# A change to a kernel

A Trainium2 kernel in Tile for eight cores. Each change is traced through the code before it is run; then its result is given, and at the end why.

## The inputs

From the reference program:

~~~python
kernel_name = 'mk_macaron_d1_jaxref_r2_dce682'
~~~

The reference program's inputs, by name, type and shape, before any split over the cores:

~~~text
L0_attn_x: bfloat16 [2, 2048, 2048]
L0_attn_A_log: bfloat16 [2048, 16]
L0_attn_D: bfloat16 [2048]
L0_attn_x_proj_w: bfloat16 [96, 2048]
L0_attn_dt_proj_w: bfloat16 [2048, 64]
L0_attn_dt_proj_b: bfloat16 [2048]
L0_ffn_W_res: bfloat16 [16, 2048]
L0_ffn_W_pre: bfloat16 [4, 2048]
L0_ffn_W_post: bfloat16 [4, 2048]
L0_ffn_H_res_base: bfloat16 [4, 4]
L0_ffn_H_pre_base: bfloat16 [4]
L0_ffn_H_post_base: bfloat16 [4]
L0_ffn_gate: bfloat16 [1]
L0_ffn_W_branch: bfloat16 [512, 512]
~~~

## The kernel

This version passes the check below.

~~~python
from concourse import mybir
import concourse.bass as bass
from concourse.masks import make_identity
from concourse.libnrt import PhysicalAddress
from concourse.replica_groups import logical_to_physical_core_id
from concourse.kernels.custom_comms.operand import get_peer_info
ALU = mybir.AluOpType
AF = mybir.ActivationFunctionType
AX = mybir.AxisListType
bf = mybir.dt.bfloat16
f32 = mybir.dt.float32
GROUPS = [list(range(8))]
NCH = 4
TC = 512
EPS_LN = 1e-5
EPS_RMS = 1.1920929e-07
def input_shard_spec():
    q = ("core_b", "hbm")
    return {
        "L0_attn_A_log": (q, None),
        "L0_attn_D": (q,),
        "L0_attn_dt_proj_w": (q, None),
        "L0_attn_dt_proj_b": (q,),
    }
def kernel(tc, ins, outs):
    nc = tc.nc
    out = outs[0]
    x = ins["L0_attn_x"]
    pid = nc.sync.partition_id()
    from contextlib import ExitStack
    with ExitStack() as st:
        cst = st.enter_context(tc.sbuf_pool(name="cst", bufs=1))
        P1 = st.enter_context(tc.sbuf_pool(name="p1", bufs=1))
        P2 = st.enter_context(tc.sbuf_pool(name="p2", bufs=2))
        SM = st.enter_context(tc.sbuf_pool(name="sm", bufs=6))
        AT = st.enter_context(ExitStack())
        PA = AT.enter_context(tc.sbuf_pool(name="pa", bufs=1))
        PA2 = AT.enter_context(tc.sbuf_pool(name="pa2", bufs=2))
        PB = st.enter_context(tc.psum_pool(name="pb", bufs=2))
        PY = st.enter_context(tc.psum_pool(name="py", bufs=1))
        PM = st.enter_context(tc.psum_pool(name="pm", bufs=2))
        nc.scalar.preload_act_table_set("natural_log_exp_and_others")
        X = [P1.tile([128, 2048], bf, name=f"x{c}") for c in range(NCH)]
        def load_x(c):
            for b in range(2):
                nc.sync.dma_start(out=X[c][b * 64:(b + 1) * 64, :], in_=x[b, bass.ds(pid * 64 + c * TC, 64), :])
        load_x(0)
        idt = cst.tile([128, 128], bf, name="idt")
        make_identity(nc, idt[:])
        eps_ln = cst.tile([128, 1], f32, name="epsln")
        nc.vector.memset(eps_ln[:], EPS_LN)
        eps_rms = cst.tile([128, 1], f32, name="epsrms")
        nc.vector.memset(eps_rms[:], EPS_RMS)
        gate = cst.tile([128, 1], bf, name="gate")
        nc.sync.dma_start(out=gate[:], in_=ins["L0_ffn_gate"][:].partition_broadcast(128))
        base = cst.tile([128, 24], bf, name="base")
        nc.sync.dma_start(out=base[:, 0:16], in_=ins["L0_ffn_H_res_base"][:, :].flatten().partition_broadcast(128))
        nc.sync.dma_start(out=base[:, 16:20], in_=ins["L0_ffn_H_pre_base"][:].partition_broadcast(128))
        nc.sync.dma_start(out=base[:, 20:24], in_=ins["L0_ffn_H_post_base"][:].partition_broadcast(128))
        wcat = PA.tile([24, 2048], bf, name="wcat", tag="h", bufs=6)
        nc.sync.dma_start(out=wcat[0:16, :], in_=ins["L0_ffn_W_res"][:, :])
        nc.sync.dma_start(out=wcat[16:20, :], in_=ins["L0_ffn_W_pre"][:, :])
        nc.sync.dma_start(out=wcat[20:24, :], in_=ins["L0_ffn_W_post"][:, :])
        for c in range(1, NCH):
            load_x(c)
        xpw = PA.tile([96, 2048], bf, name="xpw", tag="h", bufs=6)
        nc.sync.dma_start(out=xpw[:], in_=ins["L0_attn_x_proj_w"][:, :])
        wb = cst.tile([128, 4, 512], bf, name="wb")
        nc.sync.dma_start(out=wb[:], in_=ins["L0_ffn_W_branch"][:, :].rearrange("(k p) n -> p k n", p=128))
        dtw = cst.tile([128, 4, 64], bf, name="dtw")
        nc.sync.dma_start(out=dtw[:], in_=ins["L0_attn_dt_proj_w"][:, :].rearrange("(j p) r -> p j r", p=128))
        alog = cst.tile([128, 4, 16], bf, name="alog")
        nc.sync.dma_start(out=alog[:], in_=ins["L0_attn_A_log"][:, :].rearrange("(j p) n -> p j n", p=128))
        dtb_b = cst.tile([128, 4], bf, name="dtb_b")
        nc.sync.dma_start(out=dtb_b[:], in_=ins["L0_attn_dt_proj_b"][:].rearrange("(j p) -> p j", p=128))
        dsk_b = cst.tile([128, 4], bf, name="dsk_b")
        nc.sync.dma_start(out=dsk_b[:], in_=ins["L0_attn_D"][:].rearrange("(j p) -> p j", p=128))
        gh = cst.tile([128, 1], f32, name="gh")
        gp = cst.tile([128, 1], f32, name="gp")
        gm = cst.tile([128, 1], f32, name="gm")
        nc.scalar.activation(gp[:], gate[:], AF.Abs)
        nc.scalar.activation(gp[:], gp[:], AF.Exp, scale=-1.0)
        nc.vector.tensor_scalar(gp[:], gp[:], 1.0, None, ALU.add)
        nc.vector.reciprocal(gp[:], gp[:])
        nc.vector.tensor_scalar(gm[:], gate[:], 0.0, None, ALU.is_ge)
        nc.vector.tensor_scalar(gh[:], gm[:], 1.0, -0.5, ALU.mult, ALU.add)
        nc.vector.tensor_scalar(gp[:], gp[:], -0.5, None, ALU.add)
        nc.vector.tensor_tensor(gh[:], gh[:], gp[:], ALU.mult)
        nc.vector.tensor_scalar(gh[:], gh[:], 0.25, None, ALU.add)
        g1 = cst.tile([128, 1], f32, name="g1")
        nc.vector.tensor_scalar(g1[:], gh[:], -1.0, 0.5, ALU.mult, ALU.add)
        eye = cst.tile([128, 16], f32, name="eye")
        nc.vector.memset(eye[:], 0.0)
        for i in range(4):
            nc.vector.tensor_copy(eye[:, i * 5:i * 5 + 1], g1[:])
        wT = cst.tile([128, 16, 24], bf, name="wT")
        xpT = cst.tile([128, 16, 96], bf, name="xpwT")
        dwT = cst.tile([64, 4, 128], bf, name="dwT")
        for k0 in range(0, 16, 8):
            ps = PM.tile([128, 8, 128], bf, name="pm")
            for k in range(8):
                nc.tensor.transpose(ps[:, k, 0:24], wcat[:, (k0 + k) * 128:(k0 + k + 1) * 128], idt[0:24, 0:24])
            nc.vector.tensor_copy(wT[:, k0:k0 + 8, :], ps[:, :, 0:24])
        diagD = cst.tile([128, 4, 128], bf, name="diagD")
        Aneg = cst.tile([128, 4, 16], f32, name="Aneg")
        def diag(dst, src, n):
            nc.gpsimd.affine_select(dst, src.unsqueeze(2).broadcast_to([128, n, 128]), pattern=[[0, n], [-1, 128]],
                                    compare_op=ALU.is_equal, fill=0.0, base=0, channel_multiplier=1)
        def setup_attn():
            for k0 in range(0, 16, 8):
                ps = PM.tile([128, 8, 128], bf, name="pm")
                for k in range(8):
                    nc.tensor.transpose(ps[:, k, 0:96], xpw[:, (k0 + k) * 128:(k0 + k + 1) * 128], idt[0:96, 0:96])
                nc.scalar.copy(xpT[:, k0:k0 + 8, :], ps[:, :, 0:96])
            ps = PM.tile([128, 8, 128], bf, name="pm")
            for j in range(4):
                nc.tensor.transpose(ps[0:64, j, :], dtw[:, j, :], idt[:])
            nc.scalar.copy(dwT[:], ps[0:64, 0:4, :])
            diag(diagD[:], dsk_b[:], 4)
            nc.scalar.activation(Aneg[:].rearrange("p a b -> p (a b)"), alog[:].rearrange("p a b -> p (a b)"), AF.Exp)
            nc.gpsimd.tensor_scalar(Aneg[:], Aneg[:], -1.0, None, ALU.mult)
        debt = {"act": 0.0, "pool": 0.0, "pe": 0.0}
        class Meter:
            def __init__(self, eng, key, fixed, rate):
                self.eng, self.key, self.fixed, self.rate = eng, key, fixed, rate
            def __getattr__(self, name):
                f = getattr(self.eng, name)
                def call(out, *args, **kw):
                    n = 1
                    for k in out.shape[1:]:
                        n *= k
                    debt[self.key] += self.fixed + self.rate * n
                    return f(out, *args, **kw)
                return call
        S = Meter(nc.scalar, "act", 0.06, 0.00095)
        G = Meter(nc.gpsimd, "pool", 0.1, 0.0021)
        T = Meter(nc.tensor, "pe", 0.0, 0.0005)
        def layernorm(xt, xn, r2, sums=None):
            lv = SM.tile([128, 1], f32, name="lv")
            rs = SM.tile([128, 1], f32, name="rs")
            nm = SM.tile([128, 1], f32, name="nm")
            if sums is None:
                bs = SM.tile([128, 4, 6], f32, name="bs")
                for k in range(4):
                    nc.vector.bn_stats(bs[:, k, :], xt[:, k * 512:(k + 1) * 512])
                    yield
                mv = SM.tile([128, 2], f32, name="mv")
                nc.vector.bn_aggr(mv[:], bs[:].rearrange("p a b -> p (a b)"))
                mean, var = mv[:, 0:1], mv[:, 1:2]
                yield
            else:
                ng = SM.tile([128, 1], f32, name="ng")
                ss = SM.tile([128, 1], f32, name="ss")
                vr = SM.tile([128, 1], f32, name="vr")
                sj = SM.tile([128, 4], f32, name="sj")
                S.activation(sj[:], sums[:], AF.Identity, scale=-1.0 / 2048, accum_out=ng[:])
                yield
                S.activation(xn[:], xt[:], AF.Square, bias=ng[:], accum_out=ss[:])
                yield
                S.activation(vr[:], ss[:], AF.Identity, scale=1.0 / 2048)
                var = vr[:]
            S.activation(lv[:], var, AF.Ln, bias=eps_ln[:])
            S.activation(rs[:], lv[:], AF.Exp, scale=-0.5)
            if r2 is not None:
                w = SM.tile([128, 1], f32, name="w")
                S.activation(w[:], lv[:], AF.Exp, scale=-1.0)
                S.activation(w[:], var, AF.Ln, bias=eps_rms[:], scale=w[:])
                S.activation(r2[:], w[:], AF.Exp, scale=-0.5)
            yield
            if sums is None:
                nc.vector.tensor_scalar(nm[:], mean, rs[:], -1.0, ALU.mult, ALU.mult)
                yield
                nc.vector.tensor_scalar(xn[:, 0:1024], xt[:, 0:1024], mean, rs[:], ALU.subtract, ALU.mult)
                S.activation(xn[:, 1024:2048], xt[:, 1024:2048], AF.Identity, bias=nm[:], scale=rs[:])
            else:
                S.activation(nm[:], ng[:], AF.Identity, scale=rs[:])
                S.activation(xn[:], xt[:], AF.Identity, bias=nm[:], scale=rs[:])
        def transpose_half(xn, h):
            ps = PM.tile([128, 8, 128], bf, name="pm")
            for k in range(8):
                T.transpose(ps[:, k, :], xn[:, (h * 8 + k) * 128:(h * 8 + k + 1) * 128], idt[:])
            return ps
        def ffn_pre(xt, xn, Z, i, mid=False, sums=None):
            r2 = SM.tile([128, 1], f32, name="r2")
            yield from layernorm(xt, xn, r2, sums)
            yield from wait(3)
            xT = PA.tile([128, 16, 128], bf, name="xT")
            for h in range(2):
                ps = transpose_half(xn, h)
                yield
                (S.copy if h or mid else nc.vector.tensor_copy)(xT[:, h * 8:(h + 1) * 8, :], ps[:])
                yield
            lg = PM.tile([128, 24], f32, name="pm")
            for k in range(16):
                T.matmul(lg[:], xT[:, k, :], wT[:, k, :], start=(k == 0), stop=(k == 15))
            yield
            nc.vector.scalar_tensor_tensor(Z[:, i, :], lg[:], r2[:], base[:], ALU.mult, ALU.add)
            yield
        def bc(ap, n):
            return ap.unsqueeze(2).broadcast_to([ap.shape[0], ap.shape[1], n])
        def rowv(t, T):
            return t[:].rearrange("p a (i j) -> p (a i) j", j=4)
        def colv(t, T):
            return t[:].rearrange("p a (i j) -> p a j i", j=4)
        def chain(Z, coefR, coefP, T, tag):
            v = nc.vector
            G = T * 4
            L = P1.tile([128, T, 16], f32, name=f"L{tag}")
            W = P1.tile([128, T, 16], f32, name=f"W{tag}")
            r = P1.tile([128, G], f32, name=f"r{tag}")
            cc = P1.tile([128, G], f32, name=f"c{tag}")
            s = P1.tile([128, G], f32, name=f"s{tag}")
            Sx = P1.tile([128, T, 8], f32, name=f"Sx{tag}")
            sm = P1.tile([128, T * 2], f32, name=f"smx{tag}")
            Sg = Sx[:].rearrange("p a (b n) -> p a b n", n=4)
            smb = sm[:].rearrange("p (a b) -> p a b", b=2)
            smB = smb.unsqueeze(3).broadcast_to([128, T, 2, 4])
            Zs = Z[:, :, 16:24].rearrange("p a (b n) -> p a b n", n=4)
            v.tensor_scalar(L[:], Z[:, :, 0:16], 10.0, None, ALU.mult)
            v.tensor_reduce(smb, Zs, AX.X, ALU.max)
            yield
            v.tensor_reduce(s[:], rowv(L, T), AX.X, ALU.max)
            v.tensor_tensor(Sg, Zs, smB, ALU.subtract)
            yield
            v.tensor_tensor(rowv(L, T), rowv(L, T), bc(s[:], 4), ALU.subtract)
            nc.scalar.activation(Sx[:], Sx[:], AF.Exp)
            yield
            nc.scalar.activation(W[:], L[:], AF.Exp)
            v.tensor_reduce(smb, Sg, AX.X, ALU.add)
            yield
            v.tensor_reduce(s[:], rowv(W, T), AX.X, ALU.add)
            v.reciprocal(sm[:], sm[:])
            yield
            nc.scalar.activation(s[:], s[:], AF.Ln)
            v.tensor_tensor(Sg, Sg, smB, ALU.mult)
            yield
            v.tensor_tensor(rowv(L, T), rowv(L, T), bc(s[:], 4), ALU.subtract)
            v.tensor_scalar(coefP[:, :, 0:4], Sx[:, :, 0:4], 1.0, None, ALU.mult)
            v.tensor_scalar(coefP[:, :, 4:8], Sx[:, :, 4:8], 0.5, None, ALU.mult)
            yield
            s4 = s[:].rearrange("p (a j) -> p a j", j=4)
            cb = cc[:].rearrange("p (a j) -> p a j", j=4)
            rb = r[:].rearrange("p (a j) -> p a j", j=4)
            def bcol(t3):
                return t3.unsqueeze(2).broadcast_to([128, T, 4, 4])
            def brow(t3):
                return t3.unsqueeze(2).broadcast_to([128, T, 4, 4])
            def m4(t):
                return t[:].rearrange("p a (i j) -> p a i j", j=4)
            v.tensor_reduce(s4, colv(L, T), AX.X, ALU.max)
            yield
            v.tensor_tensor(m4(L), m4(L), bcol(s4), ALU.subtract)
            yield
            nc.scalar.activation(W[:], L[:], AF.Exp)
            yield
            v.tensor_reduce(s4, colv(W, T), AX.X, ALU.add)
            yield
            nc.scalar.activation(s[:], s[:], AF.Ln)
            yield
            v.tensor_tensor(m4(L), m4(L), bcol(s4), ALU.subtract)
            yield
            FL = -42.0
            A = P1.tile([128, T, 16], f32, name=f"A{tag}")
            Lc = P1.tile([128, T, 16], f32, name=f"Lc{tag}")
            G = P1.tile([128, T, 16], f32, name=f"G{tag}")
            RR = P1.tile([128, T, 16], f32, name=f"RR{tag}")
            CR = P1.tile([128, T, 16], f32, name=f"CR{tag}")
            CE = P1.tile([128, T, 16], f32, name=f"CE{tag}")
            RE = P1.tile([128, T, 16], f32, name=f"RE{tag}")
            def fl(t):
                return t[:].rearrange("p a k -> p (a k)")
            def swap(t):
                return t[:].rearrange("p a (j i) -> p a i j", i=4)
            v.memset(RR[:], 0.0)
            v.memset(CR[:], 0.0)
            for it in range(49):
                if it == 0 or it == 25:
                    if it:
                        nc.scalar.activation(rb, m4(RE)[:, :, 0, :], AF.Ln)
                        nc.scalar.activation(cb, m4(CE)[:, :, 0, :], AF.Ln)
                        yield
                        v.tensor_tensor(rb, rb, m4(Lc)[:, :, :, 3], ALU.subtract)
                        v.tensor_tensor(cb, cb, m4(A)[:, :, 3, :], ALU.subtract)
                        yield
                        v.tensor_tensor(rowv(L, T), rowv(L, T), bc(r[:], 4), ALU.add)
                        yield
                        v.tensor_tensor(m4(L), m4(L), bcol(cb), ALU.add)
                        yield
                    v.tensor_scalar(Lc[:], L[:], FL, None, ALU.max)
                    yield
                    v.tensor_tensor(m4(A), m4(Lc), m4(Lc)[:, :, :, 3:4].broadcast_to([128, T, 4, 4]), ALU.subtract)
                    yield
                    v.tensor_tensor(m4(G), m4(A), m4(A)[:, :, 3:4, :].broadcast_to([128, T, 4, 4]), ALU.subtract)
                    nc.scalar.activation(m4(CE), m4(A)[:, :, 3:4, :].broadcast_to([128, T, 4, 4]), AF.Exp)
                    yield
                    v.tensor_tensor(m4(RR)[:, :, :, 1:4], m4(G)[:, :, :, 0:3], m4(G)[:, :, :, 1:4], ALU.subtract)
                    v.tensor_tensor(swap(CR)[:, :, 1:4, :], m4(G)[:, :, 0:3, :], m4(G)[:, :, 1:4, :], ALU.subtract)
                    yield
                    nc.scalar.activation(m4(RR)[:, :, :, 1:4], m4(RR)[:, :, :, 1:4], AF.Exp)
                    nc.scalar.activation(m4(CR)[:, :, :, 1:4], m4(CR)[:, :, :, 1:4], AF.Exp)
                    yield
                v.tensor_tensor_scan(fl(W), fl(RR), fl(CE), 0.0, ALU.mult, ALU.add)
                yield
                if T > 1:
                    v.reciprocal(rb, m4(W)[:, :, :, 3])
                    yield
                    v.tensor_copy(m4(RE), bcol(rb))
                else:
                    v.reciprocal(m4(RE), bcol(m4(W)[:, :, :, 3]))
                yield
                v.tensor_tensor_scan(fl(W), fl(CR), fl(RE), 0.0, ALU.mult, ALU.add)
                yield
                if T > 1:
                    v.reciprocal(cb, m4(W)[:, :, :, 3])
                    yield
                    v.tensor_copy(m4(CE), bcol(cb))
                else:
                    v.reciprocal(m4(CE), bcol(m4(W)[:, :, :, 3]))
                yield
            nc.scalar.activation(G[:], G[:], AF.Exp)
            v.tensor_tensor(m4(W), swap(RE), m4(CE), ALU.mult)
            yield
            v.tensor_tensor(W[:], W[:], G[:], ALU.mult)
            yield
            for a in range(T):
                v.scalar_tensor_tensor(coefR[:, a, :], W[:, a, :], gh[:], eye[:], ALU.mult, ALU.add)
            yield
        def together(*gens):
            gens = list(gens)
            while gens:
                for g in list(gens):
                    if next(g, gens) is gens:
                        gens.remove(g)
        def urgent(gen):
            while True:
                with tc.high_priority():
                    if next(gen, gen) is gen:
                        return
                yield
        YBR = {}
        def ffn_branch(k, xn, cp):
            dpre = P1.tile([128, 4, 128], bf, name="dpre")
            diag(dpre[:], cp[:, 0:4], 4)
            dpost = P1.tile([128, 4, 128], bf, name=f"dpost{k[1]}")
            diag(dpost[:], cp[:, 4:8], 4)
            pp = PM.tile([128, 4, 128], f32, name="pm")
            for cb in range(4):
                for n in range(4):
                    nc.tensor.matmul(pp[:, cb, :], xn[:, n * 512 + cb * 128:n * 512 + (cb + 1) * 128], dpre[:, n, :],
                                     start=(n == 0), stop=(n == 3))
            xp = P1.tile([128, 4, 128], bf, name="xpre")
            nc.scalar.copy(xp[:], pp[:])
            py = PM.tile([128, 512], f32, name="pm")
            for cb in range(4):
                nc.tensor.matmul(py[:], xp[:, cb, :], wb[:, cb, :], start=(cb == 0), stop=(cb == 3))
            y = P1.tile([128, 512], bf, name=f"ybr{k[1]}")
            nc.scalar.copy(y[:], py[:])
            YBR[k] = (dpost, y)
        def wait(n):
            for _ in range(n):
                yield
        def ffn_mix(k, xt, xn, cr, xo, sums=None):
            dpost, y = YBR[k]
            dgr = []
            for s in range(4):
                d = P2.tile([128, 4, 128], bf, name="dgr", bufs=4)
                diag(d[:], cr[:, s * 4:s * 4 + 4], 4)
                debt["pool"] += 0.6
                dgr.append(d)
            yield from wait(5)
            for s in range(4):
                po = PM.tile([128, 512], f32, name="pm")
                T.matmul(po[:], idt[:], xt[:, s * 512:(s + 1) * 512], start=True, stop=False)
                T.matmul(po[:], dpost[:, s, :], y[:], start=False, stop=False)
                for j in range(4):
                    T.matmul(po[:], dgr[s][:, j, :], xn[:, j * 512:(j + 1) * 512], start=False, stop=(j == 3))
                yield
                S.activation(xo[:, s * 512:(s + 1) * 512], po[:], AF.Identity,
                                     accum_out=None if sums is None else sums[:, s:s + 1])
                yield
        ASRC = [PA.tile([128, 8, 5, 64], bf, name=f"asrc{i}") for i in range(2)]
        zero = PA.tile([128, 2048], bf, name="zero", tag="h", bufs=6)
        nc.gpsimd.memset(zero[:], 0.0)
        for i in range(2):
            nc.gpsimd.memset(ASRC[i][96:128, :, 4, :], 0.0)
        REC, YSRC, YDST = [None] * NCH, [None] * NCH, [None] * NCH
        def attn_send(c, x1, mid, sums=None):
            xn = XN[c]
            yield from layernorm(x1, xn, None, sums)
            yield from wait(3)
            src = ASRC[c % 2]
            for h in range(2):
                ps = transpose_half(xn, h)
                yield
                for b in range(2):
                    (S.copy if b or mid else nc.vector.tensor_copy)(
                        src[:, b * 4 + h * 2:b * 4 + h * 2 + 2, 0:4, :],
                        ps[:].rearrange("p (q j) (b t) -> p q j b t", j=4, b=2)[:, :, :, b, :])
                yield
            px = PM.tile([96, 2, 64], f32, name="pm")
            for k in range(16):
                q, j = k // 4, k % 4
                T.matmul(px[:], xpT[:, k, :],
                                 src[:].rearrange("p (b q) j t -> p b q j t", b=2)[:, :, q, j, :], start=(k == 0), stop=(k == 15))
            yield
            for b in range(2):
                (S.copy if b or mid else nc.vector.tensor_copy)(
                    src[0:96, b * 4:b * 4 + 4, 4, :], px[:, b, :].unsqueeze(1).broadcast_to([96, 4, 64]))
            yield
            while c >= 2 and (c - 2, 3) not in PYT:
                yield
            rec = PA2.tile([128, 8, 5, 64], bf, name="arec")
            with tc.collective(replica_groups=GROUPS, shared_outs=[rec[:]], sems=1) as cc:
                (sem,) = cc.sems
                inc = cc.remote_dma_broadcast_einops(
                    rec[:].rearrange("p r j t -> p r (j t)"), src[:].rearrange("p r j t -> p r (j t)"),
                    remote_sem=sem, rearrange="R p S f -> S p R f")
                cc.wait_inc(sem, inc, acquire=[rec[:]])
            REC[c] = rec
            yield
        carry = cst.tile([128, 4, 16], bf, name="carry")
        CUR, PREP = {}, [None] * NCH
        GDONE = [0] * NCH
        DG = [nc.dram_tensor(f"dg{g}", [128 * 2049], bf) for g in range(4)]
        for g in range(4):
            nc.sync.dma_start(out=DG[g][0:128 * 2048].rearrange("(a e) -> a e", a=128), in_=zero[:])
            nc.sync.dma_start(out=DG[g][128 * 2048:128 * 2049].rearrange("(a e) -> a e", a=1), in_=zero[0:1, 0:128])
        def refill(c, g, Bt, cd):
            cb = PA.tile([128, 4, TC], bf, name=f"Cb{g}")
            nc.sync.dma_start(out=cb[:].rearrange("p n t -> p (n t)"),
                              in_=cd[4 * g:4 * g + 4, :].flatten().partition_broadcast(128))
            d = PA.tile([128, 4, 4, 128], bf, name=f"dgB{g}")
            if c == 0 and g == 0:
                diag(d[:].rearrange("p a n t -> p (a n) t"), Bt[:, g, :], 16)
            else:
                dg = DG[g]
                with nc.allow_non_contiguous_dma("diagonal"):
                    nc.sync.dma_start(
                        out=dg[:].rearrange("(a e) -> a e", e=2049)[:, 0:2048].rearrange("a (k b) -> a k b", b=128)[:, :, 0:1],
                        in_=Bt[:, g, :].unsqueeze(2))
                nc.sync.dma_start(out=d[:].rearrange("p a n t -> p (a n t)"),
                                  in_=dg[0:128 * 2048].rearrange("(a e) -> a e", a=128))
            cw = None
            if c:
                cw = PA.tile([128, 4, 4], bf, name=f"cw{g}")
                nc.gpsimd.tensor_tensor(cw[:], carry[:, :, g * 4:g * 4 + 4], A0[c][:, :, g * 4:g * 4 + 4], ALU.mult)
            CUR[c, g] = (cb, d, cw)
        def prep(c):
            rec = REC[c]
            cd = nc.dram_tensor(f"cd{c}", [16, TC], bf)
            nc.sync.dma_start(out=cd[:, :].rearrange("n (r t) -> n r t", r=8), in_=rec[80:96, :, 4, :])
            Bt = PA2.tile([128, 4, 16], bf, name="Bt")
            pt = PM.tile([128, 4, 96], bf, name="pm")
            for tb in range(4):
                for u in range(2):
                    nc.tensor.transpose(pt[u * 64:(u + 1) * 64, tb, :], rec[0:96, 2 * tb + u, 4, :], idt[0:96, 0:96])
            yield
            S.copy(Bt[:].rearrange("p g (b n) -> p g b n", n=4), pt[:, :, 64:80].rearrange("p b (g n) -> p g b n", n=4))
            yield
            dts, pds, azs, dtxs, pts = {}, {}, {}, {}, {}
            def dt_mm(j):
                pds[j] = PM.tile([128, TC], f32, name="pm")
                T.matmul(pds[j][:], dwT[:, j, :], rec[0:64, :, 4, :], start=True, stop=True)
            def dt_abs(j):
                azs[j] = PA.tile([128, TC], f32, name="az"), PA.tile([128, TC], f32, name="rz")
                S.activation(azs[j][0][:], pds[j][:], AF.Abs, bias=dtb[:, j:j + 1])
                S.activation(azs[j][1][:], pds[j][:], AF.Relu, bias=dtb[:, j:j + 1])
            def dt_ln(j):
                dt = dts[j] = PA.tile([128, TC], f32, name="dt", bufs=8)
                dtx = dtxs[j] = PA2.tile([128, TC], bf, name="dtx", bufs=4)
                az, rz = azs[j]
                S.activation(az[:], az[:], AF.Exp, scale=-1.0)
                S.activation(az[:], az[:], AF.Ln, bias=1.0)
                v = nc.vector if c == 0 and j == 0 else G
                v.tensor_tensor(dt[:], az[:], rz[:], ALU.add)
                v.tensor_tensor(dtx[:].rearrange("p (r t) -> p r t", r=8), dt[:].rearrange("p (r t) -> p r t", r=8),
                                rec[:, :, j, :], ALU.mult)
            def dtx_tr(j):
                pts[j] = PM.tile([128, 4, 128], bf, name="pm")
                for tb in range(4):
                    T.transpose(pts[j][:, tb, :], dtxs[j][:, tb * 128:(tb + 1) * 128], idt[:])
            def dtx_ev(j):
                dtxT = PA2.tile([128, 4, 128], bf, name="dtxT", bufs=8)
                S.copy(dtxT[:], pts[j][:])
                DT[c, j] = (dts[j], dtxT)
                if c:
                    if j == 0:
                        A0[c] = PA2.tile([128, 4, 16], f32, name="A0")
                    S.activation(A0[c][:, j, :], Aneg[:, j, :], AF.Exp, scale=dts[j][:, 0:1])
            if c == 0:
                refill(c, 0, Bt, cd)
                for j in range(4):
                    for f in (dt_mm, dt_abs, dt_ln, dtx_tr, dtx_ev):
                        f(j)
                        if f is not dt_abs:
                            yield
            else:
                plan = sorted(((3 * j + k, j, f) for j in range(4)
                               for k, f in ((0, dt_mm), (1, dt_abs), (2, dt_ln), (6, dtx_tr), (7, dtx_ev))),
                              key=lambda z: z[:2])
                for _, j, f in plan:
                    f(j)
                    yield
            for g in range(1 if c == 0 else 0, 4):
                while c and GDONE[c - 1] <= g:
                    yield
                refill(c, g, Bt, cd)
                yield
        DT, PYT, PEND, A0 = {}, {}, [], {}
        items = [(c, g, j) for c in range(NCH) for g in range(4) for j in range(4)]
        def flush():
            c, g, j, h = PEND.pop(0)
            if g == 0:
                PYT[c, j] = PY.tile([128, TC], f32, name=f"py{j}")
                nc.tensor.matmul(PYT[c, j][:], diagD[:, j, :], REC[c][:, :, j, :], start=True, stop=False)
            y = PYT[c, j]
            for m in range(4):
                nc.tensor.matmul(y[:], idt[:], h[:, m, :], start=False, stop=(g == 3 and m == 3))
            if g < 3:
                return
            if j == 0:
                YSRC[c] = PA2.tile([128, 8, 4, 64], bf, name="ysrc")
            nc.scalar.copy(YSRC[c][:, :, j, :], y[:].rearrange("p (r t) -> p r t", r=8))
            if j < 3:
                return
            ysrc = YSRC[c]
            ydst = PA.tile([128, 8, 4, 64], bf, name="ydst")
            with tc.collective(replica_groups=GROUPS, shared_outs=[ydst[:]], sems=1) as cc:
                (sem,) = cc.sems
                inc = cc.remote_dma_broadcast_einops(
                    ydst[:].rearrange("p r j t -> p r (j t)"), ysrc[:].rearrange("p r j t -> p r (j t)"),
                    remote_sem=sem, rearrange="R p S f -> S p R f")
                cc.wait_inc(sem, inc, acquire=[ydst[:]])
            YDST[c] = ydst
        def attention(c, pump):
            def need(d, k):
                for _ in range(200):
                    if k in d:
                        return d[k]
                    pump(True)
                assert False, k
            AQ = {}
            def expo(i):
                _, g, j = items[i // 4]
                dt, _ = need(DT, (c, j))
                a = PA.tile([128, TC], f32, name="a", bufs=8)
                nc.scalar.activation(a[:], dt[:], AF.Exp, scale=Aneg[:, j, g * 4 + i % 4:g * 4 + i % 4 + 1])
                AQ[i] = a
            nxt = i0 = c * 64
            for it in range(c * 16, c * 16 + 16):
                _, g, j = items[it]
                Cb, dgB, cw = need(CUR, (c, g))
                _, dtxT = need(DT, (c, j))
                h = PA.tile([128, 4, TC], bf, name="h", bufs=6)
                for m in range(4):
                    n = g * 4 + m
                    ahead = it * 4 + m + (6 if c or it >= 4 else 2)
                    while nxt <= min(ahead, i0 + 63):
                        expo(nxt)
                        nxt += 1
                    a = AQ.pop(it * 4 + m)
                    pb = PB.tile([128, TC], f32, name="pb")
                    for tb in range(4):
                        nc.tensor.matmul(pb[:, tb * 128:(tb + 1) * 128], dtxT[:, tb, :], dgB[:, tb, m, :], start=True,
                                         stop=(tb > 0 or c == 0))
                        if tb == 0 and c:
                            nc.tensor.matmul(pb[:, 0:1], idt[:], cw[:, j, m:m + 1], start=False, stop=True)
                    nc.vector.tensor_tensor_scan(h[:, m, :], a[:], pb[:], 0.0, ALU.mult, ALU.add)
                    pump()
                v = nc.vector if j == 3 and g >= 2 else nc.gpsimd
                if c < NCH - 1:
                    v.tensor_copy(carry[:, j, g * 4:g * 4 + 4], h[:, :, TC - 1])
                v.tensor_tensor(h[:], h[:], Cb[:], ALU.mult)
                PEND.append((c, g, j, h))
                if len(PEND) > 3:
                    flush()
                if j == 3:
                    GDONE[c] = g + 1
        def add_y(c, xt, sums):
            while YDST[c] is None:
                yield
            if c < NCH - 1:
                yield from wait(10)
            v5 = YDST[c][:].rearrange("p (b q) j t -> p b q j t", b=2)
            for q in range(4):
                ps = PM.tile([128, 512], f32, name="pm")
                T.matmul(ps[:], idt[:], xt[:, q * 512:(q + 1) * 512], start=True, stop=False)
                for j in range(4):
                    for b in range(2):
                        T.matmul(ps[b * 64:(b + 1) * 64, j * 128:(j + 1) * 128], v5[:, b, q, j, :], idt[:],
                                         start=False, stop=(j == 3))
                yield
                S.activation(xt[:, q * 512:(q + 1) * 512], ps[:], AF.Identity, accum_out=sums[:, q:q + 1])
                yield
        dtb = cst.tile([128, 4], f32, name="dtb")
        nc.vector.tensor_copy(dtb[:], dtb_b[:])
        def seq(*gens):
            for g in gens:
                yield from g() if callable(g) else g
        def run(gen):
            for _ in gen:
                pass
        XN = [P1.tile([128, 2048], bf, name=f"xn{c}") for c in range(NCH)]
        GRP = [(0, [0]), (1, [1, 2, 3])]
        def chain_tiles(tag, T):
            return (P1.tile([128, T, 24], f32, name=f"Z{tag}"), P1.tile([128, T, 16], f32, name=f"cR{tag}"),
                    P1.tile([128, T, 8], f32, name=f"cP{tag}"))
        ZA, ZB = chain_tiles("a", 1), chain_tiles("b", 3)
        run(urgent(ffn_pre(X[0], XN[0], ZA[0], 0)))
        together(urgent(chain(*ZA, 1, "s1")),
                 seq(*[ffn_pre(X[c], XN[c], ZB[0], c - 1, True) for c in range(1, 4)], chain(*ZB, 3, "s3")))
        setup_attn()
        zi = [(ZA, 0)] + [(ZB, c - 1) for c in range(1, NCH)]
        for c, (z, i) in enumerate(zi):
            ffn_branch((1, c), XN[c], z[2][:, i, :])
        def tok1(c):
            z, i = zi[c]
            sums = SM.tile([128, 4], f32, name="sums") if c else None
            yield from ffn_mix((1, c), X[c], XN[c], z[1][:, i, :], X[c], sums)
            yield from attn_send(c, X[c], c > 0, sums)
        with tc.high_priority():
            run(tok1(0))
        Z2 = [(chain_tiles("c", 2), [0, 1]), (chain_tiles("e", 1), [2]), (chain_tiles("d", 1), [3])]
        z2 = [(z, k.index(c)) for c in range(NCH) for z, k in Z2 if c in k]
        def tok2(c):
            sums = SM.tile([128, 4], f32, name="sums")
            yield from add_y(c, X[c], sums)
            yield from ffn_pre(X[c], XN[c], z2[c][0][0], z2[c][1], c < 3, sums)
        def preps():
            for c in range(NCH):
                while REC[c] is None:
                    yield
                if c:
                    yield from wait(8)
                yield from prep(c)
        streams = [preps(), seq(wait(10), tok1(1), tok1(2), tok1(3), tok2(0), tok2(1), tok2(2))]
        def pump(force=False):
            for k, v in (("act", 0.55), ("pool", 0.2), ("pe", 0.6)):
                debt[k] = max(0.0, debt[k] - v)
            for s in streams:
                if force or (debt["act"] < 0.8 and debt["pool"] < 3.0 and debt["pe"] < 2.0):
                    next(s, None)
        with tc.manual_schedule(engines={mybir.EngineType.PE, mybir.EngineType.Activation, mybir.EngineType.Pool,
                                         mybir.EngineType.DVE}):
            for c in range(NCH):
                attention(c, pump)
        while PEND:
            flush()
        for s in streams:
            run(s)
        together(urgent(seq(tok2(3), chain(*Z2[2][0], 1, "s1"))), chain(*Z2[0][0], 2, "s2"), chain(*Z2[1][0], 1, "s4"))
        AT.close()
        with tc.sbuf_pool(name="po", bufs=1, reuse_waits="tile") as PO:
            og = [PO.tile([128, 8, 2048], bf, name=f"og{c}") for c in range(NCH)]
            with tc.collective(replica_groups=GROUPS, shared_outs=[o[:] for o in og], sems=NCH) as cc:
                for c in range(NCH):
                    z, i = z2[c]
                    ffn_branch((2, c), XN[c], z[2][:, i, :])
                    run(ffn_mix((2, c), X[c], XN[c], z[1][:, i, :], X[c]))
                for c in range(NCH):
                    for arm in tc.SwitchCoreId([mybir.EngineType.Pool]):
                        r = arm.logical % 8
                        root = PhysicalAddress.from_phys(
                            logical_to_physical_core_id(arm.logical - r, arm.node_id_4), node_id=arm.node_id_4)
                        peer = get_peer_info(arm.pa, root)
                        cc.remote_dma(og[c][:, r, :], X[c][:], remote_sem=cc.sems[c], pid=peer.peer_pid,
                                      routing_id=peer.peer_routing_id, dma_engine_mask=peer.peer_dma_mask)
                        if r == 0:
                            srcs = [PhysicalAddress.from_phys(logical_to_physical_core_id(arm.logical + k, arm.node_id_4),
                                                              node_id=arm.node_id_4) for k in range(8)]
                            cc.wait_inc(cc.sems[c], sum(bin(get_peer_info(s, root).peer_dma_mask).count("1") for s in srcs),
                                        acquire=[og[c][:]])
                    with tc.If(pid == 0):
                        for b in range(2):
                            nc.sync.dma_start(
                                out=out[b, c * TC:(c + 1) * TC, :].rearrange("(r t) d -> t r d", r=8),
                                in_=og[c][b * 64:(b + 1) * 64, :, :])
~~~

## The check

Each version is built for the chip and then run in the instruction-level simulator with its race detector on. The run must end, and the outputs must be finite and agree with the reference within bounds. A version can fail by a data race, a semaphore race, a deadlock, NaN or inf, wrong values, a read of memory that it has not written, or a refusal by the build. The simulator fills memory that was never written with NaN and refuses most reads of bytes that still belong to an earlier tile. Tile gives a tile its slot at its first write; tiles of one tag take their slots in the order in which the code first writes them, while other ready work may be reordered; a deadlock over slots is found when the kernel is built.

## Change 1, to the kernel above

~~~diff
--- before.py
+++ after.py
@@ -471,9 +471,8 @@
                 az, rz = azs[j]
                 S.activation(az[:], az[:], AF.Exp, scale=-1.0)
                 S.activation(az[:], az[:], AF.Ln, bias=1.0)
-                v = nc.vector if c == 0 and j == 0 else G
-                v.tensor_tensor(dt[:], az[:], rz[:], ALU.add)
-                v.tensor_tensor(dtx[:].rearrange("p (r t) -> p r t", r=8), dt[:].rearrange("p (r t) -> p r t", r=8),
+                G.tensor_tensor(dt[:], az[:], rz[:], ALU.add)
+                G.tensor_tensor(dtx[:].rearrange("p (r t) -> p r t", r=8), dt[:].rearrange("p (r t) -> p r t", r=8),
                                 rec[:, :, j, :], ALU.mult)
             def dtx_tr(j):
                 pts[j] = PM.tile([128, 4, 128], bf, name="pm")
@@ -489,11 +488,13 @@
                     S.activation(A0[c][:, j, :], Aneg[:, j, :], AF.Exp, scale=dts[j][:, 0:1])
             if c == 0:
                 refill(c, 0, Bt, cd)
-                for j in range(4):
-                    for f in (dt_mm, dt_abs, dt_ln, dtx_tr, dtx_ev):
+                for step in (((dt_mm, 0), (dt_abs, 0), (dt_ln, 0), (dt_mm, 1), (dtx_tr, 0), (dtx_ev, 0)),
+                             ((dt_abs, 1), (dt_ln, 1)), ((dt_mm, 2),), ((dt_abs, 2), (dt_ln, 2)),
+                             ((dtx_tr, 1), (dtx_ev, 1)), ((dt_mm, 3),), ((dt_abs, 3), (dt_ln, 3)), ((dtx_tr, 2), (dtx_ev, 2)),
+                             (), ((dtx_tr, 3), (dtx_ev, 3))):
+                    for f, j in step:
                         f(j)
-                        if f is not dt_abs:
-                            yield
+                    yield
             else:
                 plan = sorted(((3 * j + k, j, f) for j in range(4)
                                for k, f in ((0, dt_mm), (1, dt_abs), (2, dt_ln), (6, dtx_tr), (7, dtx_ev))),
@@ -506,7 +507,7 @@
                     yield
                 refill(c, g, Bt, cd)
                 yield
-        DT, PYT, PEND, A0 = {}, {}, [], {}
+        DT, PYT, PEND, A0, YUSED = {}, {}, [], {}, []
         items = [(c, g, j) for c in range(NCH) for g in range(4) for j in range(4)]
         def flush():
             c, g, j, h = PEND.pop(0)
@@ -524,6 +525,8 @@
             if j < 3:
                 return
             ysrc = YSRC[c]
+            while c and c - 1 not in YUSED:
+                pump(True)
             ydst = PA.tile([128, 8, 4, 64], bf, name="ydst")
             with tc.collective(replica_groups=GROUPS, shared_outs=[ydst[:]], sems=1) as cc:
                 (sem,) = cc.sems
@@ -591,6 +594,8 @@
                                          start=False, stop=(j == 3))
                 yield
                 S.activation(xt[:, q * 512:(q + 1) * 512], ps[:], AF.Identity, accum_out=sums[:, q:q + 1])
+                if q == 3:
+                    YUSED.append(c)
                 yield
         dtb = cst.tile([128, 4], f32, name="dtb")
         nc.vector.tensor_copy(dtb[:], dtb_b[:])
@@ -622,23 +627,36 @@
             run(tok1(0))
         Z2 = [(chain_tiles("c", 2), [0, 1]), (chain_tiles("e", 1), [2]), (chain_tiles("d", 1), [3])]
         z2 = [(z, k.index(c)) for c in range(NCH) for z, k in Z2 if c in k]
+        ZREADY = []
         def tok2(c):
             sums = SM.tile([128, 4], f32, name="sums")
             yield from add_y(c, X[c], sums)
             yield from ffn_pre(X[c], XN[c], z2[c][0][0], z2[c][1], c < 3, sums)
+            if c == 1:
+                ZREADY.append(Z2[0][0][0])
         def preps():
             for c in range(NCH):
                 while REC[c] is None:
                     yield
                 if c:
                     yield from wait(8)
+                    LIM[0] = 2.5
                 yield from prep(c)
-        streams = [preps(), seq(wait(10), tok1(1), tok1(2), tok1(3), tok2(0), tok2(1), tok2(2))]
+        LIM = [9.0, 2.5, 9.0]
+        def lim(i, v):
+            LIM[i] = v
+            return iter(())
+        def chain_when(z, T, tag):
+            while z[0] not in ZREADY:
+                yield
+            yield from chain(*z, T, tag)
+        early = chain_when(Z2[0][0], 2, "s2")
+        streams = [preps(), seq(wait(14), tok1(1), lambda: lim(1, 0.8), tok1(2), tok2(0), tok1(3), tok2(1), tok2(2)), early]
         def pump(force=False):
             for k, v in (("act", 0.55), ("pool", 0.2), ("pe", 0.6)):
                 debt[k] = max(0.0, debt[k] - v)
-            for s in streams:
-                if force or (debt["act"] < 0.8 and debt["pool"] < 3.0 and debt["pe"] < 2.0):
+            for s, m in zip(streams, LIM):
+                if force and s is not early or debt["act"] < m and debt["pool"] < 2 * m + 2 and debt["pe"] < 4.0:
                     next(s, None)
         with tc.manual_schedule(engines={mybir.EngineType.PE, mybir.EngineType.Activation, mybir.EngineType.Pool,
                                          mybir.EngineType.DVE}):
@@ -646,9 +664,9 @@
                 attention(c, pump)
         while PEND:
             flush()
-        for s in streams:
+        for s in streams[:2]:
             run(s)
-        together(urgent(seq(tok2(3), chain(*Z2[2][0], 1, "s1"))), chain(*Z2[0][0], 2, "s2"), chain(*Z2[1][0], 1, "s4"))
+        together(urgent(seq(tok2(3), chain(*Z2[2][0], 1, "s1"))), early, chain(*Z2[1][0], 1, "s4"))
         AT.close()
         with tc.sbuf_pool(name="po", bufs=1, reuse_waits="tile") as PO:
             og = [PO.tile([128, 8, 2048], bf, name=f"og{c}") for c in range(NCH)]
~~~

### Trace

1. Hunks in order.
 - `dt_ln`: chunk 0, j = 0 moves from VectorE to GpSimd (tiles dt, dtx, az, rz, all SBUF).
 - `prep`, c == 0: ten grouped steps replace the one-by-one loop. PM tag "pm" (2 banks) and tags az/rz (1 slot each) are touched.
 - `YUSED`: a list appended at the last `add_y` quarter; `flush` pumps until c-1 is in it, before `ydst` (1 slot).
 - `tok2`/`ZREADY`/`chain_when`/`early`: the T = 2 chain may start inside attention.
 - `LIM`: a gate per stream; `tok2(0)` now precedes `tok1(3)`; `wait(10)` becomes `wait(14)`.
 - Tail: `streams[:2]` are run, and `early` goes into `together`.

2. Operands on GpSimd. `G.tensor_tensor(dt[:], az[:], rz[:], ALU.add)` and the multiply by `rec[:, :, j, :]` touch SBUF only. GpSimd's lack of PSUM access does not matter. `G` inside `prep` is the Meter; the `G` tiles are local to `chain`. Legal.

3. Python names. `lim` and `LIM` exist before any stream is advanced. `yield from g() if callable(g) else g` gets a lambda returning `iter(())`, so it yields nothing. `Z2[0][0][0]` is the Z tile and `z[0]` in `chain_when` is the same object, so `in` matches by identity. `zip(streams, LIM)` has three of each.

4. Chunk 0 by hand. `need(CUR,(0,0))` forces pumps: pump 1 transposes pt, pump 2 evacuates it, pump 3 runs refill 0 and step one. Step one on PE is mm0, mm1, tr0: pds0 and pds1 take the two banks, and tr0 needs pds0 freed. ScalarE's order is abs0 (frees pds0), the two az activations, then ev0. GpSimd's ln0 sits between them and depends on nothing later. Could stream 1 hold a PM bank there? It is at its third yield of `wait(14)`, so no.
 Step two's abs1 needs the az slot, freed by GpSimd ln0, already issued. Afterwards mm2/abs2, tr1/ev1, mm3/abs3, tr2/ev2 and tr3/ev3 never have more than one bank live. Step ten is at pump 12; stream 1 leaves its wait at pump 15. Stream 0's gate is 9.0 against 2.5, so stream 1 cannot overtake it.

5. Demand in attention(0). At it = 0, m = 2, `expo(4)` needs DT[0,1]; two forced pumps reach step five, which sets it. DT[0,2] arrives with step eight and DT[0,3] with step ten, before `expo(8)` and `expo(12)` need them or by a few forced pumps. Far below 200.

6. Can `while c and c - 1 not in YUSED: pump(True)` spin for ever? `flush` runs from attention, not inside a stream, so no generator is re-entered.
 - c = 1: item 31 is flushed after item 34. REC[2] exists, so `tok1(2)` is done; next is `tok2(0)`, whose YDST[0] was set at item 18. It reaches q == 3.
 - c = 2: flushed after item 50. attention(3) has started, so `tok1(3)` is done; `tok2(1)` has YDST[1].
 - c = 3: flushed after the loop; `tok2(2)` has YDST[2].
 Each ends. The loop also puts the readers of the old `ydst` before the collective that takes its only slot.

7. Does `tok1(3)` behind `tok2(0)` starve attention(3)? At the worst about 21 steps of `tok2(0)`, 30 of `tok1(3)`, 8 waits and 23 of prep remain, about 82 forced pumps of the 200. `attn_send(3)` waits for PYT[1,3], set at about item 22, so rec[1]'s readers are already issued before its slot is reused.

8. PM under unequal gates. For c ≥ 1 the plan gives tr(j), mm(j+2), ev(j), abs(j+2), so stream 0 has two banks wanted while stream 1 may hold a third tile for long at gate 0.8. PE then stops at mm(j+2) until ev(j). Does ev(j) get through on ScalarE? Its input tr(j) is already done on PE. Ahead of it can stand `a` exponentials: exp(i+6) needs the slot of a(i-2) of 8, freed by scan i-2. If mm is issued in pump i, ev must follow within about two items, or an exponential would need scan(i+1) behind the stalled PE.

9. The gap from mm to ev. Stream 0 passes if act < 2.5. Neither tr nor mm adds act debt. Stream 1 adds only below 0.8, at most about 2.1, so about 2.9, which decays by 0.55 to under 2.5 at the next pump. Pool debt is raised by stream 0 in `dt_ln`, before tr, and in unforced pumps by stream 1 only when below 3.6, so in those it cannot cross 7 between mm and ev. PE debt rises 1.54 per mix quarter with 0.6 decay per pump, starting low after `wait(5)`; over four quarters it stays near or under 4. So ev follows at the next pump or so. If instead stream 1 writes a bank at the same pump as mm, it waits for that same ev. The suspicion closes, by margin rather than by a guard.

10. Other slots. dt (8) and dtxT (8): prep(c) starts only after prep(c-1) has refilled g = 3, behind GDONE[c-2] = 4, so chunk c-2's readers are issued. Cb, dgB and cw keep their `GDONE[c - 1] <= g` wait. "sums" makes seven tiles on six slots, the seventh long after the first is read.

11. `early`. It starts only after `tok2(1)` ends, when both rows of Z "c" are written (i = 0 by `tok2(0)`, i = 1 by `tok2(1)`). Its tiles carry tag s2, used once each, in P1, with no PSUM. Its ScalarE and VectorE instructions depend only on earlier-issued ones. `together` finishes it, or removes it if exhausted, before `ffn_branch((2, c), ...)` reads cP. Its values do not depend on when it is issued.

12. Cross-engine ordering. New issue orders are still traced by Tile, which inserts the semaphores; VectorE's reads of PSUM and PE's writes stay within whole tiles. All cores issue the same sequence of collectives, because the debts do not depend on the core. X[0] and XN[0] are rewritten by `tok2(0)` after `ffn_mix` and `attn_send` of chunk 0 have been issued.

13. Weighing. No certain fault was found. The riskiest place is the PM rotation under separate gates, a deadlock if the gap of step 9 grew; it is closed by the plan placing ev directly after mm, with stream 0's gate at 2.5. The riskiest new access is the reuse of `ydst`, closed by the YUSED loop. The forecast is a pass.

Verdict before the run: it passes the check (chance of passing: 77 in 100).

### Result

The version passed the check.

## Why change 1 passed

A near version deadlocked:

~~~text
concourse.bass_interp.DeadlockException: Deadlock detected!
Tile ydst_3418 (needed by I-3419, InstRemoteDMABroadcastHostgenTriggerAnt from kernel.py::529) is waiting for a slot of tag 'ydst' (without tag= or offset=, a tile's tag is its name) of pool 'pa' (bufs=1); all of that tag's slots are held by ydst_2553.
Tile a_3683 (needed by I-3684, InstActivation from kernel.py::548) is waiting for a slot of tag 'a' (without tag= or offset=, a tile's tag is its name) of pool 'pa' (bufs=8); all of that tag's slots are held by a_3547, a_3556, a_3583, a_3594, a_3612, a_3623, a_3658, a_3669.
[cut]
~~~

From that version to this one:

~~~diff
--- before.py
+++ after.py
@@ -508,5 +508,5 @@
                 refill(c, g, Bt, cd)
                 yield
-        DT, PYT, PEND, A0 = {}, {}, [], {}
+        DT, PYT, PEND, A0, YUSED = {}, {}, [], {}, []
         items = [(c, g, j) for c in range(NCH) for g in range(4) for j in range(4)]
         def flush():
@@ -526,4 +526,6 @@
                 return
             ysrc = YSRC[c]
+            while c and c - 1 not in YUSED:
+                pump(True)
             ydst = PA.tile([128, 8, 4, 64], bf, name="ydst")
             with tc.collective(replica_groups=GROUPS, shared_outs=[ydst[:]], sems=1) as cc:
@@ -593,4 +595,6 @@
                 yield
                 S.activation(xt[:, q * 512:(q + 1) * 512], ps[:], AF.Identity, accum_out=sums[:, q:q + 1])
+                if q == 3:
+                    YUSED.append(c)
                 yield
         dtb = cst.tile([128, 4], f32, name="dtb")
@@ -648,5 +652,5 @@
             yield from chain(*z, T, tag)
         early = chain_when(Z2[0][0], 2, "s2")
-        streams = [preps(), seq(wait(14), tok1(1), lambda: lim(1, 0.8), tok1(2), tok1(3), tok2(0), tok2(1), tok2(2)), early]
+        streams = [preps(), seq(wait(14), tok1(1), lambda: lim(1, 0.8), tok1(2), tok2(0), tok1(3), tok2(1), tok2(2)), early]
         def pump(force=False):
             for k, v in (("act", 0.55), ("pool", 0.2), ("pe", 0.6)):
~~~

The easiest place to break is `ydst`: one slot of pool `pa`, written by chunk c's collective in `flush` and read by `add_y(c)`. Tag order is the order of first writes in the code, and chunk c's collective can take the slot only once every read of chunk c-1's tile has been issued ahead of what stalls on it.

`while c and c - 1 not in YUSED: pump(True)` secures that: `YUSED.append(c)` runs after the quarter q == 3 of `add_y`, whose matmuls are the last readers through `v5`. The loop ends because `pump(True)` skips the gates and nothing ahead of those readers in the stream is still blocked: when chunk 1 is flushed `YDST[0]` is set and `tok2(0)` is next or under way, and each later one likewise. Placing `tok2(0)` before `tok1(3)` shortens the loop but is not what ends it, since the wait of `tok1(3)` on `PYT[1, 3]` is already met by then.

The near version lacked the loop, the append and that order. Its message has `ydst_3418` waiting for the slot held by `ydst_2553`, and `a_3683` waiting while eight `a` tiles are held. Likely the manually ordered ScalarE stream reached an `a` exponential whose slot depended on scans and matmuls stuck behind work needing the new `ydst`, while the old tile's readers came later; the printed part of the message does not show these links.

On a chip. No chip run of this version is shown, and a pass in the simulator leaves that open.

The trace in hindsight. The forecast was right. Step 6 decided it: the loop ends for c = 1, 2 and 3, and it puts the old tile's readers ahead of the collective, which the near version's message confirms as the real danger.

Step 13 ranks the PM rotation as riskiest; the run shows only that it did not deadlock here, and step 9's margins stay estimates. Step 7's 82 forced pumps is an upper estimate, under the 200 of `range(200)`. The pass settles, for the simulator, the doubts on PM in steps 8 and 9 and on starvation in step 7. Two steps are false by the code, without changing the verdict. Step 5's two forced pumps should be four: the setup has already charged `debt` through `S` and `T` (about 13 for "pe") and nothing resets it, so the unforced pumps at m = 0 and 1 advance no stream, and steps two to five all come from forced pumps; the pump numbers of step 4 hold only as counts of stream advances. Step 9's claim that stream 1 adds only below 0.8 leaves out forced pumps, which advance it at any debt, so 2.9 is not a bound after them.

To carry over. When streams feeding a manually ordered schedule are reordered or gated, check for each one-slot tag written by a collective that the previous tile's last reader is issued before the next collective, and that any loop forcing this can end.
